# A change to a kernel

A Trainium2 kernel in raw Bass. Each change is traced through the code before it is run; then its result is given, and at the end why.

## The inputs

From the reference program:

~~~python
kernel_name = 'mk_lm_tower_d2_tok_ids512_r4_e5d470'
~~~

The reference program's inputs, by name, type and shape:

~~~text
x: int32 [128, 128]
L0_tok_conv_w: float32 [128, 8000, 3]
L0_attn_Wq: float32 [128, 128]
L0_attn_Wk: float32 [128, 128]
L0_attn_Wv: float32 [128, 128]
L0_attn_gn_weight: float32 [128]
L0_attn_gn_bias: float32 [128]
L0_ffn_gate_w: float32 [128, 8]
L0_ffn_gate_b: float32 [8]
L0_ffn_w1: float32 [8, 128, 512]
L0_ffn_b1: float32 [8, 512]
L0_ffn_w2: float32 [8, 512, 128]
L0_ffn_b2: float32 [8, 128]
L1_attn_wq: complex64 [8, 16, 16]
L1_attn_wk: complex64 [8, 16, 16]
L1_attn_wv: complex64 [8, 16, 16]
L1_attn_w1: complex64 [128, 128]
L1_attn_w2: complex64 [128, 128]
L1_attn_gn_scale: float32 [128]
L1_attn_gn_bias: float32 [128]
L1_ffn_gfc1_w: float32 [128, 128]
L1_ffn_gfc1_b: float32 [128]
L1_ffn_gfc2_w: float32 [8, 128]
L1_ffn_gfc2_b: float32 [8]
L1_ffn_W1: float32 [512, 128]
L1_ffn_b1: float32 [512]
L1_ffn_W2: float32 [128, 512]
L1_ffn_b2: float32 [128]
L1_ffn_ln_g: float32 [128]
L1_ffn_ln_b: float32 [128]
L1_ffn_tv_W1: float32 [8, 512, 128]
L1_ffn_tv_b1: float32 [8, 512]
L1_ffn_tv_W2: float32 [8, 128, 512]
L1_ffn_tv_b2: float32 [8, 128]
L1_ffn_tv_ln_g: float32 [8, 128]
L1_ffn_tv_ln_b: float32 [8, 128]
~~~

## The kernel

This version passes the check below. Parts that the changes do not touch are left out, as marked.

~~~python
from contextlib import ExitStack
import numpy as np
import concourse.bass as bass
from concourse import mybir
ALU = mybir.AluOpType
ACT = mybir.ActivationFunctionType
AX = mybir.AxisListType
F32 = mybir.dt.float32
I32 = mybir.dt.int32
U32 = mybir.dt.uint32
P = 128
T = 128
D = 128
NB = 128
GB = 4
GT = GB * T
NG = NB // GB
TAPS = 3
HEADS = 8
DH = D // HEADS
L = T // 2
# ... lines 22 to 26 left out
TILE = 512
LIST = NB * T + TILE
SLOTS = (2 * NB * T) // TILE + E - 1
SEQS = 16
PASSES = NB // SEQS
SPLIT = P // (E + 1)
ROWS = SPLIT * (E + 1)
# ... lines 34 to 36 left out
class Group:
    def __init__(self, n, par, turn):
        self.n, self.par, self.turn = n, par, turn
    def is_past(self, m):
        return not isinstance(self.n, int) or self.n >= m
    def after(self):
        return Group(self.n + 1, 1 - self.par, self.turn + self.par)
    def before(self):
# ... lines 45 to 54 left out
def over(ap, shape):
    return ap.to_broadcast(shape)
def retention_phase(nc, h_all, w_all, pos_all, counts, sent_d, ids_d, table_d, wq_d, wqs_d, wkkv_d,
                    gn_w_d, gn_b_d, tabs_d, tabs_c_d, gate_w_d, gate_c_d):
    with ExitStack() as ctx:
        def sb(name, shape, dt=F32):
# ... lines 61 to 68 stand in the diff
        wq = sb("wq", [P, D])
        wqs = sb("wqs", [P, D])
        wkkv = sb("wkkv", [P, 3 * D])
        gn_w = sb("gn_w", [P, 1])
# ... lines 73 to 81 stand in the diff
        eps = sb("eps", [P, 1])
        lg = sb("lg", [P, GB, E])
# ... lines 84 to 97 left out
        rstd = sb("rstd", [P, GB])
        shift = sb("shift", [P, GB])
# ... lines 100 to 106 stand in the diff
        rstd_mid = sb("rstd_mid", [P, GB])
        xn_mid = sb("xn_mid", [P, 2, GB, D])
        xT_mid = sb("xT_mid", [P, GT])
# ... lines 110 to 112 left out
        xT = sb("xT", [P, 2, GT])
# ... lines 114 to 117 left out
        kvs = sb("kvs", [P, GB * HEADS])
        kstd = sb("kstd", [P, GB * HEADS])
        krs = sb("krs", [P, GB * HEADS])
        kn = sb("kn", [P, GB, D])
# ... lines 122 to 132 stand in the diff
        ids_ready = sem("ids_ready")
        tok_made = sem("tok_made")
        h_ready = sem("h_ready")
        stats_ready = sem("stats_ready")
# ... lines 137 to 141 left out
        xT_ready = sem("xT_ready")
        k_full = sem("k_full")
        krot_ready = sem("krot_ready")
        v_ready = sem("v_ready")
# ... lines 146 to 153 left out
        k_turned = sem("k_turned")
        kT_ready = sem("kT_ready")
# ... lines 156 to 168 stand in the diff
        mid_std = sem("mid_std")
        mid_rstd = sem("mid_rstd")
# ... lines 171 to 174 left out
        mid_xT = sem("mid_xT")
        gated = sem("gated")
        lg_ready = sem("lg_ready")
# ... lines 178 to 183 left out
        placed = sem("placed")
        kept = sem("kept")
        pos_kept = sem("pos_kept")
        weights_step = sem("weights_step")
# ... lines 188 to 195 stand in the diff
            sp.dma_start(ids[:], ids_d).then_inc(ids_loaded, 16)
            sp.dma_start(tabs_c[:], tabs_c_d).then_inc(loaded, 16)
            sp.dma_start(tabs[:], tabs_d).then_inc(loaded, 16)
            sp.dma_start(wkkv[:], wkkv_d).then_inc(loaded, 16)
            sp.dma_start(wq[:], wq_d).then_inc(loaded, 16)
            sp.dma_start(wqs[:], wqs_d).then_inc(loaded, 16)
# ... lines 202 to 206 left out
        def _(pool):
            def take_ids(g):
                if g.is_past(2):
                    pool.wait_ge(h_ready, g.n - 1)
# ... lines 211 to 265 left out
            for n in range(NG - 3, NG):
                scatter(Group(n, n % 2, n // 2))
            for i in range(2):
                pool.wait_ge(scattered[i], (NG // 2) * (2 * GB) * 16)
        @block.tensor
        def _(pe):
# ... lines 272 to 362 stand in the diff
                                 start=False, stop=True).then_inc(ranked, 1)
            def step(g, place):
                nxt = None if place == "last" else g.after()
                ahead = None if place in ("last", "last but one") else nxt.after()
                prev = None if place == "first" else g.before()
# ... lines 368 to 428 stand in the diff
            tok(g1)
            turn_x(g1)
            run_groups(pe, step)
        @block.scalar
        def _(act):
# ... lines 434 to 447 stand in the diff
            def normalise(g):
                act.wait_ge(shift_ready, g.n + 1)
                if g.is_past(1):
                    act.wait_ge(x_turned, g.n)
                for b in range(GB):
                    s = nc.scalar.activation(xn[:, b, :], h_all[:, bass.ds(g.n * GB + b, 1), :], ACT.Identity,
                                             scale=rstd[:, b:b + 1], bias=shift[:, b:b + 1])
                s.then_inc(xn_ready, 1)
            def mid_normalise(g):
# ... lines 457 to 459 left out
                for b in range(GB):
                    s = nc.scalar.activation(xn_mid[:, g.par, b, :], h_all[:, bass.ds(g.n * GB + b, 1), :],
                                             ACT.Identity, scale=rstd_mid[:, b:b + 1], bias=shift_mid[:, b:b + 1])
                s.then_inc(mid_xn, 1)
            def mid_ln_std(g):
                act.wait_ge(mid_mv, g.n + 1)
# ... lines 466 to 472 stand in the diff
                nc.scalar.activation(lg_all[:, at, :], lg[:], ACT.Copy)
                nc.scalar.activation(top_all[:, at, :], top[:, :, 0:2], ACT.Copy).then_inc(kept, 1)
            def k_square(g):
                act.wait_ge(kcen_ready, g.n + 1)
                nc.scalar.activation(ksq[:], kcen[:], ACT.Square).then_inc(ksq_ready, 1)
            def k_std(g):
# ... lines 479 to 490 stand in the diff
                ahead = None if place in ("last", "last but one") else nxt.after()
                prev = None if place == "first" else g.before()
# ... lines 493 to 521 stand in the diff
                    gate_keep(routed)
                    for left in (prev, g):
# ... lines 524 to 535 stand in the diff
            k_std(g0)
            k_copy(g0)
            ln_std(g1)
# ... lines 539 to 544 left out
            for k, sign in ((0, -1.0), (1, 1.0)):
                nc.scalar.activation(w_all[:, :, k], share[:], ACT.Sigmoid, scale=sign).then_inc(weights_step, 1)
        @block.vector
        def _(dve):
            v = nc.vector
            def heads(x):
# ... lines 551 to 567 stand in the diff
                    s = v.bn_stats(stats[:, b, :], h_all[:, bass.ds(g.n * GB + b, 1), :])
                s.then_inc(stats_ready, 1)
            def mean_var(g):
                for b in range(GB):
                    s = v.bn_aggr(mv[:, b, :], stats[:, b, :])
                s.then_inc(mv_ready, 1)
            def ln_scale(g):
                dve.wait_ge(std_ready, g.n + 1)
                v.reciprocal(rstd[:], std[:]).then_inc(rstd_ready, 1)
                dve.wait_ge(rstd_ready, g.n + 1)
                v.scalar_tensor_tensor(out=shift[:], in0=mv[:, :, 0], scalar=-1.0, in1=rstd[:], op0=ALU.mult,
                                       op1=ALU.mult).then_inc(shift_ready, 1)
            def k_rotate(g, b):
# ... lines 581 to 594 stand in the diff
                v.tensor_reduce(ksum[:], heads(kx[:]), AX.X, ALU.add).then_inc(ksum_ready, 1)
                dve.wait_ge(ksum_ready, g.n + 1)
                v.scalar_tensor_tensor(
                    out=heads(kcen[:]), in0=over(ksum[:].unsqueeze(2), [P, GB * HEADS, DH]), scalar=-1.0 / DH,
                    in1=heads(kx[:]), op0=ALU.mult, op1=ALU.add).then_inc(kcen_ready, 1)
            def k_var(g):
                dve.wait_ge(ksq_ready, g.n + 1)
                v.tensor_reduce(kvs[:], heads(ksq[:]), AX.X, ALU.add).then_inc(kvs_ready, 1)
            def k_scale(g):
                dve.wait_ge(kstd_ready, g.n + 1)
                v.reciprocal(krs[:], kstd[:]).then_inc(krs_ready, 1)
                dve.wait_ge(krs_ready, g.n + 1)
                if g.is_past(1):
# ... lines 608 to 625 stand in the diff
            def mid_ln_stats(g):
                for b in range(GB):
                    s = v.bn_stats(stats_mid[:, b, :], h_all[:, bass.ds(g.n * GB + b, 1), :])
                s.then_inc(mid_stats, 1)
            def mid_mean_var(g):
                for b in range(GB):
                    s = v.bn_aggr(mv_mid[:, b, :], stats_mid[:, b, :])
                s.then_inc(mid_mv, 1)
            def mid_ln_scale(g):
# ... lines 635 to 639 left out
                v.scalar_tensor_tensor(out=shift_mid[:], in0=mv_mid[:, :, 0], scalar=-1.0, in1=rstd_mid[:],
                                       op0=ALU.mult, op1=ALU.mult).then_inc(mid_shift, 1)
            def gate_sum(g):
# ... lines 643 to 645 left out
                v.tensor_tensor(lg[:], route_bank[:, 0:GB * E].rearrange("p (b e) -> p b e", b=GB), gate_b,
                                ALU.add).then_inc(lg_ready, 1)
# ... lines 648 to 665 left out
            def count(g):
                v.tensor_copy(taken[:, 0, :], taken[:, GB, :]).then_inc(chosen_step, 1)
                dve.wait_ge(chosen_step, g.n * 4 + 4)
                for b in range(GB):
                    v.tensor_tensor(taken[:, b + 1, :], taken[:, b, :], both[:, b, :], ALU.add).then_inc(counted, 1)
                    dve.wait_ge(counted, g.n * GB + (b + 1))
            def place_tokens(g):
                dve.wait_ge(ranked, g.n + 1)
                v.tensor_tensor(spot[:], route_bank[:, 0:GB * E].rearrange("p (b e) -> p b e", b=GB), region,
                                ALU.add).then_inc(place_step, 1)
# ... lines 676 to 680 left out
                v.tensor_reduce(pos_f[:], picked[:], AX.X, ALU.add).then_inc(place_step, 1)
# ... lines 682 to 685 left out
                v.tensor_copy(pos_cur[:, g.par, :, :], pos_f[:]).then_inc(placed, 1)
            def step(g, place):
                nxt = None if place == "last" else g.after()
                ahead = None if place in ("last", "last but one") else nxt.after()
# ... lines 690 to 756 stand in the diff
                    gate_sum(routed)
                if place == "last":
                    def rank(g):
                        dve.wait_ge(lg_ready, g.n + 1)
                        find_top(g)
                        dve.wait_ge(top_ready, g.n + 1)
# ... lines 763 to 775 stand in the diff
                    mid_mean_var(g)
# ... lines 777 to 779 left out
                    dve.wait_ge(ranked, NG + 1)
# ... lines 781 to 789 stand in the diff
            ln_stats(g0)
            dve.wait_ge(stats_ready, 1)
            mean_var(g0)
            ln_scale(g0)
            q_rotate(g0, 0)
# ... lines 795 to 801 stand in the diff
            h_sum(g1)
            dve.wait_ge(h_ready, 2)
            ln_stats(g1)
            dve.wait_ge(stats_ready, 2)
# ... lines 806 to 808 left out
            dve.wait_ge(kept, NG)
            largest = top_all[:, :, 0:1]
            v.tensor_tensor(lg_all[:], lg_all[:], over(largest, [P, NB, E]), ALU.subtract).then_inc(weights_step, 1)
            v.tensor_tensor(top_all[:, :, 1], top_all[:, :, 1], top_all[:, :, 0], ALU.subtract).then_inc(weights_step, 1)
            dve.wait_ge(weights_step, 4)
            v.tensor_reduce(exp_sum[:], lg_all[:], AX.X, ALU.add).then_inc(weights_step, 1)
# ... lines 815 to 817 left out
            v.scalar_tensor_tensor(out=share[:], in0=top_all[:, :, 1], scalar=-1.0, in1=exp_sum[:],
                                   op0=ALU.add, op1=ALU.mult).then_inc(weights_step, 1)
def experts_phase(nc, pos_all, counts, sent_d, done_d, pack_d, slot_d, ident_d):
    with ExitStack() as ctx:
        def sb(name, shape, dt=F32):
            return ctx.enter_context(nc.sbuf_tensor("b_" + name, shape, dt))
        def sem(name):
            return ctx.enter_context(nc.semaphore("b_" + name))
        J = TILE // P
        C = FF // P
        x_bank, y_bank, back_bank = (ctx.enter_context(nc.psum_tensor(f"b_bank{i}", [P, 512], F32)) for i in range(3))
        h_bank = [ctx.enter_context(nc.psum_tensor(f"b_hbank{i}", [P, 512], F32)) for i in range(C)]
        ident = sb("ident", [P, P])
# ... lines 831 to 836 left out
        before = sb("before", [P, SLOTS, E])
# ... lines 838 to 850 left out
        xT = sb("xT", [P, TILE])
# ... lines 852 to 863 left out
        xT_ready = sem("xT_ready")
# ... lines 865 to 938 left out
        def _(pe):
            def turn_x(s):
                pe.wait_ge(x_loaded[s.par], s.turn * 16 + 16)
                if s.is_past(1):
                    pe.wait_ge(xT_ready, s.n)
                for j in range(J):
                    m = nc.tensor.transpose(x_bank[:, j * P:(j + 1) * P], x[:, s.par, j, :], ident[:])
                m.then_inc(x_turned, 1)
# ... lines 947 to 1067 left out
def complex_retention_phase(nc, h_all, w_all, pos_all, done_d, wqk_d, wv_d, w1_d, w2_d, gn_d, decay_d, k_decay_d,
                            q_decay_d, blocks_d, ident_d, tv, tv_d, tv_loaded):
    with ExitStack() as ctx:
        def sb(name, shape, dt=F32):
            return ctx.enter_context(nc.sbuf_tensor("c_" + name, shape, dt))
        def sem(name):
            return ctx.enter_context(nc.semaphore("c_" + name))
        ps = [ctx.enter_context(nc.psum_tensor(f"c_bank{i}", [P, 512], F32)) for i in range(8)]
        score_bank, z_bank, post_bank, work = ps[0:4], ps[4], ps[5], ps[6:8]
# ... lines 1077 to 1084 left out
        decay = sb("decay", [P, 4, L])
# ... lines 1086 to 1088 left out
        ident = sb("ident", [P, P])
        eps = sb("eps", [P, 1])
        pair_mask, of_head = blocks[:, 0:32], (blocks[:, 32:33], blocks[:, 33:34])
        cur_pos = sb("cur_pos", [P, 2, GB, 2], U32)
        rows = sb("rows", [P, 2, GB, 2, D])
# ... lines 1094 to 1099 left out
        xn = sb("xn", [P, 2, GB, D])
        xT = sb("xT", [P, 2, GT])
# ... lines 1102 to 1107 left out
        masked = sb("masked", [P, 2, 4, 2, 2, 2, L])
# ... lines 1109 to 1121 left out
        h_ready = sem("h_ready")
# ... lines 1123 to 1129 left out
        q_ready = sem("q_ready")
# ... lines 1131 to 1134 left out
        v_ready = sem("v_ready")
        state_full = sem("state_full")
        state_ready = sem("state_ready")
        scored = sem("scored")
        mask_done = sem("mask_done")
# ... lines 1140 to 1214 left out
            def turn_x(g):
                pe.wait_ge(xn_ready, g.n + 1)
                if g.is_past(1):
                    pe.wait_ge(state_ready, g.n)
                for b in range(GB):
                    m = nc.tensor.transpose(work[0][:, b * T:(b + 1) * T], xn[:, g.par, b, :], ident[:])
                m.then_inc(x_turned, 1)
            def q_proj(g, i):
                if i == 0:
                    pe.wait_ge(x_copied, g.n * 3 + 1)
                    if g.is_past(1):
                        pe.wait_ge(v_ready, g.n * 2)
                else:
                    pe.wait_ge(x_copied, g.n * 3 + 3)
                nc.tensor.matmul(work[1 - i][:], bilinear[:, i, :], xT[:, g.par, :], start=True,
                                 stop=True).then_inc(q_full, 1)
            def gate(g, place):
                if place == "last":
                    pe.wait_ge(v_ready, g.n * 2 + 2)
                else:
                    pe.wait_ge(q_ready, g.n * 2 + 3)
                nc.tensor.matmul(work[1][:], w1[:], xT[:, g.par, :], start=True, stop=True).then_inc(gate_full, 1)
# ... lines 1237 to 1372 left out
            def ln_std(g):
                act.wait_ge(mv_ready, g.n + 1)
                nc.scalar.activation(std[:], mv[:, :, 1], ACT.Sqrt, bias=eps[:, 0:1]).then_inc(std_ready, 1)
# ... lines 1376 to 1404 left out
            def v_copy(g, i):
                act.wait_ge(v_full, g.n * 2 + i + 1)
                nc.scalar.activation(vx[:, g.par, 2 * i:2 * i + 2, :, :].rearrange("p b c d -> p (b c d)"),
                                     work[i][:], ACT.Copy).then_inc(v_ready, 1)
            def z_copy(g, p):
                act.wait_ge(z_full, g.n * 2 + p + 1)
                nc.scalar.activation(z[:, :, 2 * p:2 * p + 2, :], z_bank[:].rearrange("p (k i t) -> p k i t", k=2, i=2),
                                     ACT.Copy).then_inc(z_ready, 1)
# ... lines 1413 to 1485 left out
            def mean_var(g):
                for b in range(GB):
                    s = v.bn_aggr(mv[:, b, :], stats[:, b, :])
                s.then_inc(mv_ready, 1)
            def ln_scale(g):
                dve.wait_ge(std_ready, g.n + 1)
                if g.is_past(1):
                    dve.wait_ge(xn_ready, g.n)
                v.reciprocal(rstd[:], std[:]).then_inc(scale_step, 1)
                dve.wait_ge(scale_step, g.n * 2 + 1)
                v.scalar_tensor_tensor(out=shift[:], in0=mv[:, :, 0], scalar=-1.0, in1=rstd[:], op0=ALU.mult,
                                       op1=ALU.mult).then_inc(scale_step, 1)
            def mask(g, p, r):
                dve.wait_ge(scored, g.n * 8 + 4 * p + (r + 1))
                if r == 0 and g.is_past(1):
                    dve.wait_ge(z_full, g.n * 2 + p - 1)
                v.tensor_tensor(masked[:, p, r, :, :, :, :].rearrange("p i c k t -> p (i c k) t"),
                                score_bank[r][:].rearrange("p (x t) -> p x t", t=L),
                                over(decay[:, r:r + 1, :], [P, 8, L]), ALU.mult).then_inc(mask_done, 1)
# ... lines 1505 to 1611 left out
        rows = slice(DH * h, DH * h + DH)
# ... lines 1613 to 1619 left out
        def sb(name, shape, dt=F32):
            return ctx.enter_context(nc.sbuf_tensor("d_" + name, shape, dt))
        def sem(name):
            return ctx.enter_context(nc.semaphore("d_" + name))
        ps = [ctx.enter_context(nc.psum_tensor(f"d_bank{i}", [P, 512], F32)) for i in range(8)]
        h_bank, out_bank, turn_bank, gate_bank = (ps[0:2], ps[2:4]), ps[4:6], ps[6], ps[7]
# ... lines 1626 to 1628 left out
        ones = sb("ones", [E + 1, P])
# ... lines 1630 to 1634 left out
        diag = sb("diag", [ROWS, SPLIT])
        ident = sb("ident", [P, P])
# ... lines 1637 to 1641 left out
        xn = sb("xn", [P, GB, D])
        xT = sb("xT", [P, 2, SEQS, T])
# ... lines 1644 to 1657 left out
        consts = sem("consts")
# ... lines 1659 to 1667 left out
        xT_ready = sem("xT_ready")
# ... lines 1669 to 1678 left out
        out_full = sem("out_full")
# ... lines 1680 to 1765 left out
            def turn_x(q, i):
                pe.wait_ge(xn_ready, q.n * PG + (i + 1))
                if i or q.is_past(1):
                    pe.wait_ge(xT_ready, q.n * PG + i)
                for b in range(GB):
                    m = nc.tensor.transpose(turn_bank[:, b * T:(b + 1) * T], xn[:, b, :], ident[:])
                m.then_inc(x_turned, 1)
# ... lines 1773 to 2058 left out
def position_tables():
# ... lines 2060 to 2062 left out
    scale = scale_vec[None, :] ** (np.arange(T, dtype=f) / f(512.0))[:, None]
# ... lines 2064 to 2068 left out
    decay = np.where(gap >= 0, 0.9 ** np.maximum(gap, 0), 0.0)
    return np.stack([cos, sin, cos.T, sin.T, decay], axis=1).astype(f)
def shifts_and_masks():
# ... lines 2072 to 2077 stand in the diff
    return np.broadcast_to(rows[None, :, None, :], (P, 3, GB, E)).astype(np.float32)
def build(nc, a, out):
    sent = nc.dram_tensor("sent", (LIST * E + TILE * E, D), F32, kind="Internal").ap()
    done = nc.dram_tensor("done", (SLOTS * TILE, D), F32, kind="Internal").ap()
    ident = a["tabs_c"][:, 2 * P:3 * P]
    with ExitStack() as ctx:
        tv_loaded = ctx.enter_context(nc.semaphore("tv_loaded"))
        tv = ctx.enter_context(nc.sbuf_tensor("tv", [ROWS, 2, BLOCKS, P], F32))
        h_all = ctx.enter_context(nc.sbuf_tensor("h_all", [P, NB, D], F32))
# ... lines 2087 to 2141 left out
~~~

## The check

Each version is built for the chip and then run in the instruction-level simulator with its race detector on. The run must end, and the outputs must be finite and agree with the reference within bounds. A version can fail by a data race, a semaphore race, a deadlock, NaN or inf, wrong values, a read of memory that it has not written, or a refusal by the build. The simulator fills memory that was never written with NaN and refuses most reads of bytes that still belong to an earlier tile.

## Change 1, to the kernel above

~~~diff
--- before.py
+++ after.py
@@ -61,8 +61,8 @@
             return ctx.enter_context(nc.sbuf_tensor("a_" + name, shape, dt))
         def sem(name):
             return ctx.enter_context(nc.semaphore("a_" + name))
-        ps = [ctx.enter_context(nc.psum_tensor(f"a_bank{i}", [P, 512], F32)) for i in range(8)]
-        score_bank, out_bank, route_bank, x_bank, k_bank = ps[0:3], ps[3], ps[4], ps[5], ps[6:8]
+        score_banks = [ctx.enter_context(nc.psum_tensor(f"a_scores{i}", [P, 2, 512], F32)) for i in range(2)]
+        z_bank, route_bank, *work = (ctx.enter_context(nc.psum_tensor(f"a_bank{i}", [P, 512], F32)) for i in range(4))
         ids = sb("ids", [P, NB], U32)
         cur_ids = sb("cur_ids", [P, 2 * GB], U32)
         rows = sb("rows", [P, 2, GB, TAPS * D])
@@ -73,9 +73,9 @@
         gn_b = sb("gn_b", [P, 1])
         tabs = sb("tabs", [P, 5, D])
         cos_t, sin_t, cos_c, sin_c, decay = (tabs[:, i, :] for i in range(5))
-        tabs_c = sb("tabs_c", [P, 5 * P + 2])
-        shift_dn, shift_up, ident, earlier, ones = (tabs_c[:, i * P:(i + 1) * P] for i in range(5))
-        even_mask, odd_mask = tabs_c[:, 5 * P:5 * P + 1], tabs_c[:, 5 * P + 1:5 * P + 2]
+        tabs_c = sb("tabs_c", [P, 7 * P + 2])
+        shift_dn, shift_up, ident, earlier, ones, *only = (tabs_c[:, i * P:(i + 1) * P] for i in range(7))
+        of_head = (tabs_c[:, 7 * P:7 * P + 1], tabs_c[:, 7 * P + 1:7 * P + 2])
         gate_w = sb("gate_w", [P, E])
         gate_c = sb("gate_c", [P, 3, GB, E])
         gate_b, expert, region = (gate_c[:, i, :, :] for i in range(3))
@@ -100,7 +100,6 @@
         shift_mid = sb("shift_mid", [P, GB])
         k_parts = sb("k_parts", [P, GB, 2 * D])
         xn = sb("xn", [P, GB, D])
-        outT = sb("outT", [P, GT])
         stats_mid = sb("stats_mid", [P, GB, 6])
         mv_mid = sb("mv_mid", [P, GB, 2])
         std_mid = sb("std_mid", [P, GB])
@@ -122,11 +121,11 @@
         qa = sb("qa", [P, GT])
         qb = sb("qb", [P, GT])
         qx = sb("qx", [P, GT])
-        qsig = sb("qsig", [P, GT])
         qeo = sb("qeo", [P, 2, GB, 2, T])
         kT = sb("kT", [P, 2, GB, T])
-        vpad = sb("vpad", [P, 2, GB, HEADS // 2, 4, DH])
-        masked = sb("masked", [P, 4, 2, 2, T])
+        values_in = sb("values", [P, 2, GB, D])
+        masked = sb("masked", [P, 2, 4, 2, 2, T])
+        z = sb("z", [P, GB, 2, T])
         ids_loaded = sem("ids_loaded")
         loaded = sem("loaded")
         consts = sem("consts")
@@ -156,13 +155,13 @@
         q_full = sem("q_full")
         qrot_ready = sem("qrot_ready")
         qx_ready = sem("qx_ready")
-        qsig_ready = sem("qsig_ready")
         q_ready = sem("q_ready")
         scored = sem("scored")
         mask_done = sem("mask_done")
         pv_done = sem("pv_done")
-        outT_ready = sem("outT_ready")
-        out_turned = sem("out_turned")
+        z_copied = sem("z_copied")
+        out_kept = sem("out_kept")
+        out_full = sem("out_full")
         fin_done = sem("fin_done")
         mid_stats = sem("mid_stats")
         mid_mv = sem("mid_mv")
@@ -188,8 +187,6 @@
         gathered = [sem("gathered0"), sem("gathered1")]
         scattered = [sem("scattered0"), sem("scattered1")]
         LOADS = 9
-        def bank_user(u):
-            return u - 3 if u >= 2 else u - 2
         block = ctx.enter_context(nc.Block())
         @block.sync
         def _(sp):
@@ -272,91 +269,107 @@
             def tok(g):
                 pe.wait_ge(gathered[g.par], g.turn * (16 * GB) + 16 * GB)
                 if g.is_past(1):
-                    pe.wait_ge(xT_ready, g.n)
-                nc.tensor.matmul(x_bank[:], shift_dn, rows[:, g.par, :, 0:D], start=True, stop=False)
-                nc.tensor.matmul(x_bank[:], shift_up, rows[:, g.par, :, 2 * D:3 * D],
+                    pe.wait_ge(kT_ready, g.n)
+                nc.tensor.matmul(work[1][:], shift_dn, rows[:, g.par, :, 0:D], start=True, stop=False)
+                nc.tensor.matmul(work[1][:], shift_up, rows[:, g.par, :, 2 * D:3 * D],
                                  start=False, stop=True).then_inc(tok_made, 1)
-            def turn_x(g):
+            def turn_x(g, routed=None):
                 pe.wait_ge(xn_ready, g.n + 1)
-                for b in range(GB):
-                    m = nc.tensor.transpose(x_bank[:, b * T:(b + 1) * T], xn[:, b, :], ident)
+                if routed:
+                    pe.wait_ge(mid_xT, routed.n + 1)
+                elif g.is_past(1):
+                    pe.wait_ge(v_ready, g.n * GB - 1)
+                for b in range(GB):
+                    m = nc.tensor.transpose(work[0][:, b * T:(b + 1) * T], xn[:, b, :], ident)
                 m.then_inc(x_turned, 1)
-            def q_proj(g, i):
+            def q_proj(g, i, ahead):
                 if i == 0:
                     pe.wait_ge(xT_ready, g.n + 1)
-                    if g.is_past(1):
-                        pe.wait_ge(kT_ready, g.n)
-                elif g.is_past(1):
-                    pe.wait_ge(v_ready, g.n * GB)
-                nc.tensor.matmul(k_bank[i][:], (wq, wqs)[i][:], xT[:, g.par, :], start=True,
+                elif ahead:
+                    pe.wait_ge(h_ready, ahead.n + 1)
+                else:
+                    pe.wait_ge(kT_ready, g.n)
+                nc.tensor.matmul(work[i][:], (wq, wqs)[i][:], xT[:, g.par, :], start=True,
                                  stop=True).then_inc(q_full, 1)
             def kkv(g, b):
                 if b < 2:
                     pe.wait_ge(qrot_ready, g.n * 2 + (b + 1))
                 else:
                     pe.wait_ge(v_ready, g.n * GB + (b - 1))
-                nc.tensor.matmul(k_bank[b % 2][:, 0:3 * D], xT[:, g.par, b * T:(b + 1) * T], wkkv[:],
+                nc.tensor.matmul(work[b % 2][:, 0:3 * D], xT[:, g.par, b * T:(b + 1) * T], wkkv[:],
                                  start=True, stop=True).then_inc(k_full, 1)
             def turn_k(g):
                 pe.wait_ge(kn_ready, g.n + 1)
-                pe.wait_ge(v_ready, g.n * GB + 3)
-                for b in range(GB):
-                    m = nc.tensor.transpose(k_bank[0][:, b * T:(b + 1) * T], kn[:, b, :], ident)
+                pe.wait_ge(v_ready, g.n * GB + GB)
+                for b in range(GB):
+                    m = nc.tensor.transpose(work[1][:, b * T:(b + 1) * T], kn[:, b, :], ident)
                 m.then_inc(k_turned, 1)
-            def scores(g, u):
-                bp, r = u // 4, u % 4
-                if u == 0:
+            def scores(g, p):
+                if p == 0:
                     pe.wait_ge(q_ready, g.n + 1)
                     pe.wait_ge(kT_ready, g.n + 1)
-                if u >= 3 or g.is_past(1):
-                    pe.wait_ge(mask_done, g.n * 8 + (bank_user(u) + 1))
-                rr = slice(32 * r, 32 * r + 32)
+                if p or g.is_past(1):
+                    pe.wait_ge(mask_done, g.n * 4 + 2 * p)
                 for i in range(2):
-                    b = 2 * bp + i
-                    m = nc.tensor.matmul(score_bank[u % 3][:, i * 256:(i + 1) * 256], kT[rr, g.par, b, :],
-                                         qeo[rr, g.par, b, :, :], start=True, stop=True)
-                m.then_inc(scored, 1)
-            def pv(g, u):
-                bp, r = u // 4, u % 4
-                if u == 0:
+                    b = 2 * p + i
+                    for r in range(4):
+                        rr = slice(32 * r, 32 * r + 32)
+                        m = nc.tensor.matmul(score_banks[r // 2][:, r % 2, i * 256:(i + 1) * 256],
+                                             kT[rr, g.par, b, :], qeo[rr, g.par, b, :, :], start=True, stop=True)
+                        if i == 1:
+                            m.then_inc(scored, 1)
+            def values(g, p):
+                pe.wait_ge(mask_done, g.n * 4 + 2 * p + 2)
+                if p == 0:
                     pe.wait_ge(v_ready, g.n * GB + GB)
-                    if g.is_past(1):
-                        pe.wait_ge(outT_ready, g.n)
-                pe.wait_ge(mask_done, g.n * 8 + (u + 1))
+                if p or g.is_past(1):
+                    pe.wait_ge(z_copied, g.n * 2 + p)
                 for i in range(2):
-                    b = 2 * bp + i
+                    b = 2 * p + i
+                    for r in range(4):
+                        rr = slice(32 * r, 32 * r + 32)
+                        m = nc.tensor.matmul(z_bank[rr, i * 256:(i + 1) * 256], values_in[:, g.par, b, rr],
+                                             masked[:, p, r, i, :, :], start=True, stop=True)
+                m.then_inc(pv_done, 1)
+            def keep_x(g, routed, prev):
+                if routed:
+                    pe.wait_ge(lg_ready, routed.n + 1)
+                elif prev:
+                    pe.wait_ge(fin_done, prev.n + 1)
+                for b in range(GB):
+                    m = nc.tensor.matmul(route_bank[:, b * D:(b + 1) * D], xT[:, g.par, b * T:(b + 1) * T], ident,
+                                         start=(b == 0), stop=False)
+                m.then_inc(out_kept, 1)
+            def add_heads(g):
+                pe.wait_ge(z_copied, g.n * 2 + 2)
+                for b in range(GB):
                     for a in range(2):
-                        m = nc.tensor.matmul(
-                            out_bank[32 * r:32 * r + 32, b * T:(b + 1) * T],
-                            vpad[:, g.par, b, r, 2 * a:2 * a + 2, :], masked[:, u % 4, i, a, :],
-                            start=(a == 0), stop=(a == 1))
-                m.then_inc(pv_done, 1)
-            def turn_mid(g):
+                        m = nc.tensor.matmul(route_bank[:, b * D:(b + 1) * D], z[:, b, a, :], only[a],
+                                             start=False, stop=(a == 1 and b == GB - 1))
+                m.then_inc(out_full, 1)
+            def turn_mid(g, nxt):
                 pe.wait_ge(mid_xn, g.n + 1)
-                if isinstance(g.n, int) and g.n == NG - 1:
-                    pe.wait_ge(placed, NG - 1)
+                if nxt:
+                    pe.wait_ge(v_ready, nxt.n * GB + 3)
                 else:
-                    pe.wait_ge(fin_done, g.n + 2)
-                for b in range(GB):
-                    m = nc.tensor.transpose(route_bank[:, b * T:(b + 1) * T], xn_mid[:, g.par, b, :], ident)
+                    pe.wait_ge(xT_ready, NG)
+                    pe.wait_ge(mid_xT, g.n)
+                for b in range(GB):
+                    m = nc.tensor.transpose(work[0][:, b * T:(b + 1) * T], xn_mid[:, g.par, b, :], ident)
                 m.then_inc(mid_turned, 1)
-            def gate(g):
+            def gate(g, chosen, prev):
                 pe.wait_ge(mid_xT, g.n + 1)
+                if chosen:
+                    pe.wait_ge(placed, chosen.n + 1)
+                else:
+                    pe.wait_ge(fin_done, prev.n + 1)
                 for b in range(GB):
                     m = nc.tensor.matmul(route_bank[:, b * E:(b + 1) * E], xT_mid[:, b * T:(b + 1) * T],
                                          gate_w[:], start=True, stop=True)
                 m.then_inc(gated, 1)
-            def turn_out(g):
-                pe.wait_ge(outT_ready, g.n + 1)
-                if g.is_past(2):
-                    pe.wait_ge(placed, g.n - 1)
-                elif g.is_past(1):
-                    pe.wait_ge(fin_done, g.n)
-                for b in range(GB):
-                    m = nc.tensor.transpose(route_bank[:, b * T:(b + 1) * T], outT[:, b * T:(b + 1) * T], ident)
-                m.then_inc(out_turned, 1)
-            def rank_tokens(g):
+            def rank_tokens(g, finished):
                 pe.wait_ge(counted, g.n * GB + GB)
+                pe.wait_ge(fin_done, finished.n + 1)
                 pe.wait_ge(lg_ready, g.n + 1)
                 nc.tensor.matmul(route_bank[:, 0:GB * E], earlier, both[:], start=True, stop=False)
                 nc.tensor.matmul(route_bank[:, 0:GB * E], ones, taken[:, 0:GB, :],
@@ -368,61 +381,52 @@
                 routed = g.before().before() if g.is_past(2) else None
                 chosen = routed.before() if g.is_past(3) else None
                 scores(g, 0)
-                scores(g, 1)
-                if nxt:
-                    q_proj(nxt, 0)
-                    q_proj(nxt, 1)
-                scores(g, 2)
-                pv(g, 0)
-                if chosen:
-                    rank_tokens(chosen)
-                if nxt:
+                if ahead:
+                    tok(ahead)
+                if prev:
+                    values(prev, 1)
+                if nxt:
+                    q_proj(nxt, 0, ahead)
+                if prev:
+                    add_heads(prev)
+                if nxt:
+                    q_proj(nxt, 1, ahead)
                     kkv(nxt, 0)
                     kkv(nxt, 1)
-                scores(g, 3)
-                if ahead:
-                    tok(ahead)
+                if chosen:
+                    rank_tokens(chosen, prev)
                 if nxt:
                     kkv(nxt, 2)
                     kkv(nxt, 3)
-                if prev:
-                    turn_out(prev)
-                pv(g, 1)
-                scores(g, 4)
-                pv(g, 2)
-                scores(g, 5)
-                pv(g, 3)
-                scores(g, 6)
-                pv(g, 4)
                 if routed:
-                    turn_mid(routed)
-                scores(g, 7)
-                pv(g, 5)
+                    turn_mid(routed, nxt)
+                scores(g, 1)
+                values(g, 0)
                 if routed:
-                    gate(routed)
-                pv(g, 6)
+                    gate(routed, chosen, prev)
+                if ahead:
+                    turn_x(ahead, routed)
                 if nxt:
                     turn_k(nxt)
-                pv(g, 7)
-                if ahead:
-                    turn_x(ahead)
+                keep_x(g, routed, prev)
                 if place == "last":
-                    rank_tokens(routed)
-                    turn_out(g)
-                    for left in (prev, g):
-                        turn_mid(left)
-                        gate(left)
-                        rank_tokens(left)
+                    values(g, 1)
+                    add_heads(g)
+                    rank_tokens(routed, g)
+                    for left, before in ((prev, routed), (g, prev)):
+                        turn_mid(left, None)
+                        gate(left, before, None)
+                        rank_tokens(left, g)
                     pe.wait_ge(placed, NG)
                     nc.tensor.matmul(route_bank[:, 0:E], ones, taken[:, GB, :],
                                      start=True, stop=True).then_inc(ranked, 1)
             pe.wait_ge(loaded, 16 * LOADS)
-            pe.wait_ge(consts, 3)
+            pe.wait_ge(consts, 2)
             g0, g1 = Group(0, 0, 0), Group(1, 1, 0)
             tok(g0)
             turn_x(g0)
-            q_proj(g0, 0)
-            q_proj(g0, 1)
+            q_proj(g0, 0, g0)
+            q_proj(g0, 1, g0)
             for b in range(GB):
                 kkv(g0, b)
             turn_k(g0)
@@ -434,14 +438,20 @@
             def x_copy(g):
                 act.wait_ge(x_turned, g.n + 1)
                 if g.is_past(2):
-                    act.wait_ge(outT_ready, g.n - 1)
-                nc.scalar.activation(xT[:, g.par, :], x_bank[:], ACT.Copy).then_inc(xT_ready, 1)
+                    act.wait_ge(out_kept, g.n - 1)
+                nc.scalar.activation(xT[:, g.par, :], work[0][:], ACT.Copy).then_inc(xT_ready, 1)
             def v_copy(g, b):
                 act.wait_ge(krot_ready, g.n * GB + (b + 1))
-                nc.scalar.activation(
-                    vpad[:, g.par, b, :, 0:4:3, :],
-                    k_bank[b % 2][:, 2 * D:3 * D].rearrange("p (r a i) -> p r a i", r=4, a=2), ACT.Copy,
-                ).then_inc(v_ready, 1)
+                if b == 0 and g.is_past(2):
+                    act.wait_ge(pv_done, g.n * 2 - 2)
+                nc.scalar.activation(values_in[:, g.par, b, :], work[b % 2][:, 2 * D:3 * D],
+                                     ACT.Copy).then_inc(v_ready, 1)
+            def z_copy(g, p):
+                act.wait_ge(pv_done, g.n * 2 + p + 1)
+                if p == 0 and g.is_past(1):
+                    act.wait_ge(out_full, g.n)
+                nc.scalar.activation(z[:, 2 * p:2 * p + 2, :, :].rearrange("p b a t -> p (b a t)"), z_bank[:],
+                                     ACT.Copy).then_inc(z_copied, 1)
             def ln_std(g):
                 act.wait_ge(mv_ready, g.n + 1)
                 nc.scalar.activation(std[:], mv[:, :, 1], ACT.Sqrt, bias=eps[:, 0:1]).then_inc(std_ready, 1)
@@ -466,7 +476,7 @@
                 nc.scalar.activation(std_mid[:], mv_mid[:, :, 1], ACT.Sqrt, bias=eps[:, 0:1]).then_inc(mid_std, 1)
             def mid_copy(g):
                 act.wait_ge(mid_turned, g.n + 1)
-                nc.scalar.activation(xT_mid[:], route_bank[:], ACT.Copy).then_inc(mid_xT, 1)
+                nc.scalar.activation(xT_mid[:], work[0][:], ACT.Copy).then_inc(mid_xT, 1)
             def gate_keep(g):
                 act.wait_ge(top_ready, g.n + 1)
                 at = bass.ds(g.n * GB, GB)
@@ -479,12 +489,15 @@
                 act.wait_ge(kvs_ready, g.n + 1)
                 nc.scalar.activation(kstd[:], kvs[:], ACT.Sqrt, scale=1.0 / DH,
                                      bias=eps[:, 0:1]).then_inc(kstd_ready, 1)
-            def q_sigmoid(g):
+            def q_silu(g):
                 act.wait_ge(qx_ready, g.n + 1)
-                nc.scalar.activation(qsig[:], qx[:], ACT.Sigmoid).then_inc(qsig_ready, 1)
+                for a in range(2):
+                    m = nc.scalar.activation(qeo[:, g.par, :, a, :], qx[:].rearrange("p (b t) -> p b t", b=GB), ACT.Silu,
+                                             scale=of_head[a])
+                m.then_inc(q_ready, 1)
             def k_copy(g):
                 act.wait_ge(k_turned, g.n + 1)
-                nc.scalar.activation(kT[:, g.par, :, :], k_bank[0][:].rearrange("p (b t) -> p b t", b=GB),
+                nc.scalar.activation(kT[:, g.par, :, :], work[1][:].rearrange("p (b t) -> p b t", b=GB),
                                      ACT.Identity, scale=gn_w[:, 0:1], bias=gn_b[:, 0:1]).then_inc(kT_ready, 1)
             def step(g, place):
                 nxt = None if place == "last" else g.after()
@@ -493,29 +506,35 @@
                 routed = g.before().before() if g.is_past(2) else None
                 if nxt:
                     x_copy(nxt)
+                if prev:
+                    z_copy(prev, 1)
                 if g.is_past(3):
                     gate_keep(g.before().before().before())
                 if nxt:
-                    for b in range(GB):
-                        v_copy(nxt, b)
-                    q_sigmoid(nxt)
+                    v_copy(nxt, 0)
+                    v_copy(nxt, 1)
                 if routed:
                     mid_normalise(routed)
                 if nxt:
-                    k_square(nxt)
+                    v_copy(nxt, 2)
+                    v_copy(nxt, 3)
+                    q_silu(nxt)
+                if ahead:
+                    ln_std(ahead)
                 if routed:
                     mid_copy(routed)
-                if ahead:
-                    ln_std(ahead)
-                if nxt:
-                    k_std(nxt)
+                z_copy(g, 0)
                 if ahead:
                     normalise(ahead)
+                if nxt:
+                    k_square(nxt)
                 if prev:
                     mid_ln_std(prev)
                 if nxt:
+                    k_std(nxt)
                     k_copy(nxt)
                 if place == "last":
+                    z_copy(g, 1)
                     mid_normalise(prev)
                     mid_ln_std(g)
                     mid_normalise(g)
@@ -524,12 +543,12 @@
                         mid_copy(left)
                         gate_keep(left)
             act.wait_ge(loaded, 16 * LOADS)
-            act.wait_ge(consts, 3)
+            act.wait_ge(consts, 2)
             g0, g1 = Group(0, 0, 0), Group(1, 1, 0)
             ln_std(g0)
             normalise(g0)
             x_copy(g0)
-            q_sigmoid(g0)
+            q_silu(g0)
             for b in range(GB):
                 v_copy(g0, b)
             k_square(g0)
@@ -551,17 +570,17 @@
                 return x.rearrange("p b (h i) -> p (b h) i", h=HEADS)
             def of_group(g):
                 return bass.ds(g.n * GB, GB)
-            def mask(g, u):
-                dve.wait_ge(scored, g.n * 8 + (u + 1))
-                if u >= 4 or g.is_past(1):
-                    dve.wait_ge(pv_done, g.n * 8 + (u - 3))
+            def mask(g, p, i):
+                dve.wait_ge(scored, g.n * 8 + 4 * p + 2 * i + 2)
+                if i == 0 and g.is_past(1):
+                    dve.wait_ge(pv_done, g.n * 2 + p - 1)
                 v.tensor_tensor(
-                    masked[:, u % 4, :, :, :].rearrange("p i a t -> p (i a) t"),
-                    score_bank[u % 3][:].rearrange("p (x t) -> p x t", t=T),
-                    over(decay.unsqueeze(1), [P, 4, T]), ALU.mult).then_inc(mask_done, 1)
+                    masked[:, p, 2 * i:2 * i + 2, :, :, :].rearrange("p r b a t -> p (r b a) t"),
+                    score_banks[i][:].rearrange("p r (x t) -> p (r x) t", t=T),
+                    over(decay.unsqueeze(1), [P, 8, T]), ALU.mult).then_inc(mask_done, 1)
             def h_sum(g):
                 dve.wait_ge(tok_made, g.n + 1)
-                v.tensor_tensor(h_all[:, of_group(g), :], x_bank[:].rearrange("p (b d) -> p b d", b=GB),
+                v.tensor_tensor(h_all[:, of_group(g), :], work[1][:].rearrange("p (b d) -> p b d", b=GB),
                                 rows[:, g.par, :, D:2 * D], ALU.add).then_inc(h_ready, 1)
             def ln_stats(g):
                 for b in range(GB):
@@ -581,14 +600,14 @@
                 dve.wait_ge(k_full, g.n * GB + (b + 1))
                 if b == 0 and g.is_past(1):
                     dve.wait_ge(kx_ready, g.n)
-                v.tensor_tensor(k_parts[:, b, :], k_bank[b % 2][:, 0:2 * D], tabs[:, 0:2, :].rearrange("p a d -> p (a d)"),
+                v.tensor_tensor(k_parts[:, b, :], work[b % 2][:, 0:2 * D], tabs[:, 0:2, :].rearrange("p a d -> p (a d)"),
                                 ALU.mult).then_inc(krot_ready, 1)
             def q_rotate(g, i):
                 dve.wait_ge(q_full, g.n * 2 + (i + 1))
                 if i == 0 and g.is_past(1):
                     dve.wait_ge(qx_ready, g.n)
                 v.tensor_tensor(
-                    (qa, qb)[i][:].rearrange("p (b t) -> p b t", b=GB), k_bank[i][:].rearrange("p (b t) -> p b t", b=GB),
+                    (qa, qb)[i][:].rearrange("p (b t) -> p b t", b=GB), work[i][:].rearrange("p (b t) -> p b t", b=GB),
                     over((cos_c, sin_c)[i].unsqueeze(1), [P, GB, T]), ALU.mult).then_inc(qrot_ready, 1)
             def k_center(g):
                 dve.wait_ge(kx_ready, g.n + 1)
@@ -608,18 +627,8 @@
                     dve.wait_ge(kT_ready, g.n)
                 v.tensor_tensor(heads(kn[:]), heads(kcen[:]), over(krs[:].unsqueeze(2), [P, GB * HEADS, DH]),
                                 ALU.mult).then_inc(kn_ready, 1)
-            def q_silu(g):
-                dve.wait_ge(qsig_ready, g.n + 1)
-                for a, m in ((0, even_mask), (1, odd_mask)):
-                    s = v.scalar_tensor_tensor(
-                        out=qeo[:, g.par, :, a, :], in0=qx[:].rearrange("p (b t) -> p b t", b=GB), scalar=m,
-                        in1=qsig[:].rearrange("p (b t) -> p b t", b=GB), op0=ALU.mult, op1=ALU.mult)
-                s.then_inc(q_ready, 1)
-            def add_x(g):
-                dve.wait_ge(pv_done, g.n * 8 + 8)
-                v.tensor_tensor(outT[:], out_bank[:], xT[:, g.par, :], ALU.add).then_inc(outT_ready, 1)
             def finish(g):
-                dve.wait_ge(out_turned, g.n + 1)
+                dve.wait_ge(out_full, g.n + 1)
                 v.scalar_tensor_tensor(out=h_all[:, of_group(g), :], in0=route_bank[:].rearrange("p (b d) -> p b d", b=GB),
                                        scalar=0.0, in1=h_all[:, of_group(g), :],
                                        op0=ALU.max, op1=ALU.add).then_inc(fin_done, 1)
@@ -690,67 +699,50 @@
                 prev = None if place == "first" else g.before()
                 routed = g.before().before() if g.is_past(2) else None
                 chosen = routed.before() if g.is_past(3) else None
-                if prev:
-                    add_x(prev)
+                for i in range(2):
+                    mask(g, 0, i)
+                if ahead:
+                    h_sum(ahead)
+                if nxt:
+                    q_rotate(nxt, 0)
+                    q_rotate(nxt, 1)
                 if chosen:
                     dve.wait_ge(lg_ready, chosen.n + 1)
-                mask(g, 0)
-                if chosen:
                     find_top(chosen)
                     dve.wait_ge(top_ready, chosen.n + 1)
-                mask(g, 1)
-                if chosen:
                     find_index(chosen)
-                if nxt:
-                    q_rotate(nxt, 0)
+                if ahead:
+                    dve.wait_ge(h_ready, ahead.n + 1)
+                    ln_stats(ahead)
                 if chosen:
                     choose(chosen)
                     count(chosen)
-                if nxt:
-                    q_rotate(nxt, 1)
-                mask(g, 2)
-                if chosen:
-                    place_tokens(chosen)
-                if nxt:
-                    k_rotate(nxt, 0)
-                    k_rotate(nxt, 1)
-                mask(g, 3)
-                if ahead:
-                    h_sum(ahead)
-                if nxt:
-                    k_rotate(nxt, 2)
-                    k_rotate(nxt, 3)
                 if prev:
                     finish(prev)
+                if nxt:
+                    for b in range(GB):
+                        k_rotate(nxt, b)
                 if ahead:
-                    dve.wait_ge(h_ready, ahead.n + 1)
+                    dve.wait_ge(stats_ready, ahead.n + 1)
+                    mean_var(ahead)
+                for i in range(2):
+                    mask(g, 1, i)
+                if ahead:
+                    ln_scale(ahead)
+                if nxt:
+                    k_center(nxt)
                 if prev:
                     dve.wait_ge(fin_done, g.n)
-                mask(g, 4)
-                if ahead:
-                    ln_stats(ahead)
-                if nxt:
-                    q_silu(nxt)
-                    k_center(nxt)
-                if ahead:
-                    dve.wait_ge(stats_ready, ahead.n + 1)
-                mask(g, 5)
-                if ahead:
-                    mean_var(ahead)
-                if prev:
                     mid_ln_stats(prev)
                 if nxt:
                     k_var(nxt)
                 if prev:
                     dve.wait_ge(mid_stats, g.n)
-                mask(g, 6)
-                if ahead:
-                    ln_scale(ahead)
+                    mid_mean_var(prev)
+                if chosen:
+                    place_tokens(chosen)
                 if nxt:
                     k_scale(nxt)
-                if prev:
-                    mid_mean_var(prev)
-                mask(g, 7)
                 if prev:
                     mid_ln_scale(prev)
                 if routed:
@@ -763,13 +755,13 @@
                         find_index(g)
                         choose(g)
                         count(g)
-                        place_tokens(g)
                     def route(g):
                         gate_sum(g)
                         rank(g)
+                        place_tokens(g)
                     rank(routed)
-                    add_x(g)
                     finish(g)
+                    place_tokens(routed)
                     dve.wait_ge(fin_done, NG)
                     mid_ln_stats(g)
                     dve.wait_ge(mid_stats, NG)
@@ -781,9 +773,8 @@
                     v.tensor_copy(counts[:], route_bank[:, 0:E]).then_inc(consts, 1)
             v.memset(eps[:], EPS).then_inc(consts, 1)
             v.memset(taken[:], 0.0).then_inc(consts, 1)
-            v.memset(vpad[:], 0.0).then_inc(consts, 1)
             dve.wait_ge(loaded, 16 * LOADS)
-            dve.wait_ge(consts, 3)
+            dve.wait_ge(consts, 2)
             g0, g1 = Group(0, 0, 0), Group(1, 1, 0)
             h_sum(g0)
             dve.wait_ge(h_ready, 1)
@@ -795,7 +786,6 @@
             q_rotate(g0, 1)
             for b in range(GB):
                 k_rotate(g0, b)
-            q_silu(g0)
             k_center(g0)
             k_var(g0)
             k_scale(g0)
@@ -2072,6 +2062,7 @@
     head = np.arange(D) // DH
     return np.concatenate([np.eye(T, k=1), np.eye(T, k=-1), np.eye(P),
                            np.triu(np.ones((T, T)), 1), np.ones((P, P)),
+                           np.diag(head % 2 == 0), np.diag(head % 2 == 1),
                            (head % 2 == 0)[:, None], (head % 2 == 1)[:, None]], axis=1).astype(np.float32)
 def gate_table(gate_b):
     rows = np.stack([gate_b, np.arange(E, dtype=np.float32), LIST * np.arange(E, dtype=np.float32)])
~~~

### Trace

1. The diff in order.
   - PSUM becomes `score_banks` (two tensors of two banks), `z_bank`, `route_bank` and two `work` banks, which makes 8 banks.
   - `tabs_c` grows to 7P+2 columns.
   - `outT`, `qsig` and `vpad` go; `values_in` and `z` come; `masked` gains a dimension. Semaphores `z_copied`, `out_kept` and `out_full` replace `qsig_ready`, `outT_ready` and `out_turned`.
   - PE: `tok`, `turn_x`, `q_proj`, `kkv`, `turn_k`, `scores`, `values`, `keep_x`, `add_heads`, `turn_mid`, `gate`, `rank_tokens` and the step order.
   - ACT: `x_copy`, `v_copy`, `z_copy`, `mid_copy`, `q_silu`, `k_copy` and the step order.
   - DVE: `mask`, `h_sum`, the rotates, `finish` and the step order; `q_silu` and `add_x` leave it. `consts` goes from 3 to 2.
   - Host: two diagonal masks are added to `tabs_c`.

2. Tables. The host concatenates shift, shift, eye, triu, ones and two diagonals, which is 7 blocks of 128, then two columns. The device slices seven blocks, so `only` holds blocks 5 and 6 and `of_head` holds columns 896 and 897. `ident` stays at 2P:3P. The layouts agree.

3. SBUF growth per partition: `masked` +8 KiB, `z` +4, `values` minus `vpad` −4, `outT` and `qsig` −4, `tabs_c` +1, so +5 KiB. The total cannot be formed from the printed lines.

4. Can score matmuls from different row tiles share a bank? `score_banks[r // 2][:, r % 2, ...]` gives r = 0..3 four different banks, and i selects columns within one. The Trainium skill's PSUM page warns that different row tiles must not write one bank at once; each row tile here has its own bank. `mask(g, p, i)` waits for `8n + 4p + 2i + 2`, which is r = 2i+1 finished, and reads only banks r = 2i and 2i+1. `scores` waits for `mask_done >= 4n + 2p` before overwriting. These counts meet.

5. Masked and z slots. `mask(g,p,0)` waits for `pv_done >= 2n + p - 1`, which is `values(g-1,p)`. `values(g,p)` waits for `z_copied >= 2n + p`, all earlier copies of `z_bank`. `z_copy(g,0)` waits for `out_full >= n`, the previous `add_heads`. For n=1 these are 0 or 1 (so p=1 needs 1 + 1 = 2), 2 or 3, and 1. They close. `v_copy` waits for `2n - 2`, which is `values(n-2, 1)`.

6. Does another `start=True` in `route_bank` clear bits between `keep_x(g)` and `add_heads(g)`? Except in the last step, `keep_x` is the last route user in a step, and in the next step `add_heads(prev)` precedes `rank_tokens(chosen, prev)`; in the last step `add_heads(g)` follows it ahead of `rank_tokens(routed, g)`. At b=0, `start` clears the bits of the whole bank, and b=1..3 then overwrite where bits are clear, as the PSUM page states. The later matmuls add. `finish` reads after `out_full`, and `rank_tokens` waits for `fin_done`. This group is sound.

7. `qeo` is now written by ACT. `q_silu(nxt)` waits for `qx_ready`. The line that produces it is left out, but that value needs `q_rotate(nxt)`, which DVE issues after `mask(g,0,1)` waited on `scored`; the reads by `scores(g-1,1)` come earlier on the PE, whose matmuls complete in order. The order follows provided `qx` is made from `qa` and `qb`.

8. The work banks. `work[0]` carries `turn_x`, `q_proj` 0, `kkv` 0 and 2, and `turn_mid`. `work[1]` carries `tok`, `q_proj` 1, `kkv` 1 and 3, and `turn_k`. The new wait of `tok` is
   `if g.is_past(1): pe.wait_ge(kT_ready, g.n)`.
   The only printed increment of `kT_ready` is in `k_copy(g)`, after `act.wait_ge(k_turned, g.n + 1)`, one per group. `k_turned` comes from `turn_k(g)` on the PE.

9. Prologue by hand. `tok(g0)`: n=0, no wait. Then come `turn_x(g0)`, `q_proj(g0, ...)`, `kkv(g0, 0..3)` and `turn_k(g0)`, so `k_turned` = 1. In `q_proj(g0, 1, g0)` the wait is `h_ready >= 1`, and `h_sum(g0)` gives it. ACT's prologue runs `k_copy(g0)`, so `kT_ready` = 1. `tok(g1)` needs `kT_ready >= 1`, which is met: its predecessor in `work[1]` is `turn_k(g0)`. Then `turn_x(g1)` follows.

10. First step, g = 0, place "first": `nxt` = group 1, `ahead` = group 2, no `prev`. The body of `run_groups` is left out, but the prologue prepares exactly group 0 fully and group 1 up to `turn_x`, which makes the first step group 0. The PE order is
    `scores(g, 0)`, then `tok(ahead)`, ..., `q_proj(nxt, ...)`, `kkv(nxt, ...)`, `scores(g, 1)`, `values(g, 0)`, `turn_x(ahead)`, `turn_k(nxt)`.
    `tok(ahead)` has n=2 and asks for `kT_ready >= 2`. The count stands at 1.

11. Who could bring the second increment? `k_copy(group 1)` in ACT's step 0, which needs `k_turned >= 2`. That is `turn_k(nxt)`, issued by the same PE stream in the same step, after `tok(ahead)`. The PE stops at `tok(ahead)` and never reaches it.

12. Does any other path raise `kT_ready`? ACT's prologue has a single `k_copy(g0)` and its step a single `k_copy(nxt)`; each is one `then_inc(kT_ready, 1)`. The old `tok` waited for `xT_ready >= g.n`, which for group 2 meant only `x_copy(1)`, available early in step 0. The new count is thus one group too late for a `tok` moved to the head of the step.

13. The other engines in step 0. ACT does `x_copy(g1)` (its `x_turned` = 2 is issued) and then `v_copy(nxt, 0)`, which needs `krot_ready >= 5`, hence `kkv(nxt)`, not issued. DVE finishes `mask(g,0,0..1)` and stops in `h_sum(ahead)` at `tok_made >= 3`, which the stopped `tok` would give. Pool cannot raise `kT_ready` in any printed line. All three are stuck.

14. Elsewhere, `q_proj` with no `ahead` waits for `kT_ready >= nxt.n`, which is `k_copy(g)`, already done by then; that count fits. `turn_mid` waits for `v_ready >= 4*nxt.n + 3`, so `v_copy(nxt,2)` has emptied `work[0]`. No earlier fault shows.

15. Weighing. The PE wait in step 10 is a cycle through its own later `turn_k(nxt)`, met on every schedule in the first step, before any output exists. Nothing found is met sooner; the SBUF total and the left-out Pool lines remain unseen. The forecast is a deadlock.

Verdict before the run: it deadlocks (chance of passing: 3 in 100).

### Result

The version deadlocked.

~~~text
DeadlockException: Deadlock detected!
simulate(): machine quiescent with 51 timeline(s) still parked — deadlock:
  core 0 I-127: parked on SemWait { wait: SyncWait { sync_type: semaphore, id: 128, ant_name: Some("a_qrot_ready"), wait_mode: sem_ge_imm, wait_value: Some(4), wait_reg: None }, receive_overhead_ns: 8 }
  core 0 I-1541: parked on SemWait { wait: SyncWait { sync_type: semaphore, id: 115, ant_name: Some("a_krot_ready"), wait_mode: sem_ge_imm, wait_value: Some(5), wait_reg: None }, receive_overhead_ns: 8 }
  core 0 I-2158: parked on SemWait { wait: SyncWait { sync_type: semaphore, id: 105, ant_name: Some("a_tok_made"), wait_mode: sem_ge_imm, wait_value: Some(3), wait_reg: None }, receive_overhead_ns: 7 }
[cut]
~~~

## Trying a fix

Steps 10 and 11 found it. `a_tok_made` 3 is `h_sum` for group 2, `a_krot_ready` 5 is `v_copy(nxt, 0)`; `a_qrot_ready` 4 fits `kkv(nxt, 1)` or, likely, left-out Pool code. The list is cut. `tok` needs `g.n - 1`; the prologue's `tok(g1)` still needs 1.

~~~diff
--- before.py
+++ after.py
@@ -269,6 +269,8 @@
             def tok(g):
                 pe.wait_ge(gathered[g.par], g.turn * (16 * GB) + 16 * GB)
-                if g.is_past(1):
-                    pe.wait_ge(kT_ready, g.n)
+                if g.is_past(2):
+                    pe.wait_ge(kT_ready, g.n - 1)
+                elif g.is_past(1):
+                    pe.wait_ge(kT_ready, 1)
                 nc.tensor.matmul(work[1][:], shift_dn, rows[:, g.par, :, 0:D], start=True, stop=False)
                 nc.tensor.matmul(work[1][:], shift_up, rows[:, g.par, :, 2 * D:3 * D],
~~~

In step g, `tok(ahead)` now asks for g + 1 copies, the last being `k_copy(g)`, which emptied `work[1]`. `tok(g1)` keeps its wait for 1. Before `tok` of group 2, `turn_x(g1)` waits on `xn_ready`, which follows `h_sum(g1)`, so `work[1]` is free. Later `q_proj` waits on `h_ready`. The other printed counts close by hand; left-out Pool lines and values not yet compared are the remaining risk. Chance of passing: 86 in 100.

The patched version passed the check.

The run confirms the count; the patched version was not run on a chip. The patch cures the fault and gives up nothing: `scores(g, 0)` already waits for `g.n + 1` copies. The PE's own wait on `kT_ready` is not among the printed lines; that the version which passed differs in this wait alone bears the cause out. The value 4 does match the wait of `kkv(nxt, 1)`, but the printed line cannot be that wait: it comes after `tok(ahead)`, where the PE stands. The other reading, Pool code, is a guess at left-out lines. The `elif` branch was not tested alone.

## Why change 1 failed

The rule comes from the code: one engine's stream runs in order, so a wait in it can only ask for increments that do not depend on its own later instructions. Before the change `tok` wrote `x_bank`, which `turn_k` did not use, and waited `xT_ready, g.n`, which `x_copy(nxt)` gives early.

A chip would likely hang too (not run): the Trainium skill's hang page names unsatisfiable semaphore waits as a cause.

The trace in hindsight. The trace's forecast of a deadlock was right. Steps 10 and 11 decided it, and step 13 named two of the three printed waits with the right values, 5 and 3.

Step 5 is false where it says "For n=1 these are 0 or 1 (so p=1 needs 1 + 1 = 2)": `mask` waits `g.n * 2 + p - 1`, which is 1 for p=0 and 2 for p=1. Its conclusion stands. Step 9's "no wait" for `tok(g0)` holds only of `kT_ready`: `tok` always waits on `gathered[g.par]` first.

Step 3 left the space total open, which the build and the passing run of the patched version settle. Step 7 rested on the left-out maker of `qx`, step 10 on the left-out body of `run_groups`, and step 13 on left-out Pool lines; the printed waits bear out steps 10 and 13.

To carry over. When an instruction is moved earlier in an engine's stream or given a new wait, compute the awaited count for the first, a middle and the last loop trip and check that its increments do not depend, directly or through other engines, on a later instruction of that same stream.
